# A change to a kernel

A Trainium2 kernel in raw Bass. Each change is traced through the code before it is run; then its result is given, and at the end why.

## The inputs

From the reference program:

~~~python
kernel_name = 'mk_macaron_d1_jaxref_r8_f81ab6'
~~~

The reference program's inputs, by name, type and shape:

~~~text
L0_attn_x: float32 [2, 1024, 128]
L0_attn_ln_g: float32 [2, 128]
L0_attn_ln_b: float32 [2, 128]
L0_attn_W_in: float32 [2, 256, 128]
L0_attn_b_in: float32 [2, 256]
L0_attn_W_h: float32 [2, 128, 128]
L0_attn_b_h: float32 [2, 128]
L0_attn_W_out: float32 [2, 128, 128]
L0_attn_b_out: float32 [2, 128]
L0_ffn_gate_w: float32 [8, 128]
L0_ffn_expert_gate: float32 [8, 352, 128]
L0_ffn_expert_up: float32 [8, 352, 128]
L0_ffn_expert_down: float32 [8, 128, 352]
L0_ffn_shared_gate: float32 [352, 128]
L0_ffn_shared_up: float32 [352, 128]
L0_ffn_shared_down: float32 [128, 352]
~~~

## The kernel

This version passes the check below. Parts that the changes do not touch are left out, as marked.

~~~python
from contextlib import ExitStack
import concourse.bass as bass
from concourse import mybir
F32 = mybir.dt.float32
F16 = mybir.dt.float16
U32 = mybir.dt.uint32
ALU = mybir.AluOpType
ACT = mybir.ActivationFunctionType
AX = mybir.AxisListType
P = 128
STEPS = 64
SEQS = 2
TOK = STEPS * SEQS
# ... lines 14 to 24 stand in the diff
W_SCALE = 64.0
# ... lines 26 to 37 stand in the diff
FFN_IN = dict(
    dve=["stats", "moments", "normed", "low", "top_logit", "total", "inv_total", "top_probs",
         "top_index", "inv_pair"],
    pool=["eps", "rstd", "shifted", "exps", "probs", "pair", "guarded", "weights", "index_f",
          "first", "second", "mix"],
    pe=["turned", "logits"],
    act=["high", "full", "logits_copied"])
class Window:
    def __init__(self, eng, static=None, pair=None, shift=0, products=None,
                 constants=None):
        self.constants = constants
        self.eng, self.static, self.pair, self.shift = eng, static, pair, shift
        self.products = products
    def parity(self, d):
        return (self.static + d) % 2 if self.static is not None else (self.shift + d) % 2
    def tile(self, d):
        return self.static + d if self.static is not None else self.pair * 2 + (self.shift + d)
    def active(self, d, tiles):
        return self.static is None or 0 <= self.static + d < tiles
    def count(self, per, d, c, layer=0):
        if self.static is not None:
            return max(per * (self.static + d) + c, 0)
        if (per, layer) not in self.products:
            self.products[per, layer] = self.pair * (2 * per)
        return self.products[per, layer] + (per * (self.shift + d) + c)
    def apart(self, value):
        if self.static is not None:
# ... lines 65 to 68 left out
class Stage:
    def __init__(self, steps, sems):
        self.steps, self.sem = steps, sems
    def past(self, win, eng, step, d):
        steps = self.steps[eng]
        return win.count(len(steps), d, steps.index(step) + 1)
def macaron(nc, x, ln_g, ln_b, w_in, b_in, b_vh, b_h_row, w_h, w_out, b_out, gate_w, expert_gate,
            expert_up, expert_down, shared_gate, shared_up, shared_down, out):
    T = x.shape[1]
    TILES = T // STEPS
    F = shared_down.shape[0]
    CHUNKS = -(-F // P)
    CH = [min(P, F - c * P) for c in range(CHUNKS)]
    JOBS = FFNS * CHUNKS
    FIRST, LAST = -2, TILES + 2
    LOOP = (4, TILES - 2)
    with ExitStack() as ctx:
        def sb(name, shape, dt=F32):
            return ctx.enter_context(nc.sbuf_tensor(name, shape, dt))
        def sem(name):
            return ctx.enter_context(nc.semaphore(name))
        w32 = [sb(f"w32_{g}", [P, FFNS * F]) for g in range(2)]
        w_hi = [sb(f"w_hi{g}", [P, FFNS * F], F16) for g in range(2)]
        w_lo = [sb(f"w_lo{g}", [P, FFNS * F], F16) for g in range(2)]
        wd = sb("wd", [P, JOBS, P])
        wi = sb("wi", [P, LAYERS, 2 * P])
        wh = sb("wh", [P, LAYERS, P])
        wo = sb("wo", [P, LAYERS, P])
        gw = sb("gw", [P, EXPERTS])
        lng = sb("lng", [P, LAYERS])
        lnb = sb("lnb", [P, LAYERS])
        bu = sb("bu", [P, LAYERS])
        half_bu = sb("half_bu", [P, LAYERS])
        bv_row = sb("bv_row", [P, LAYERS, P])
        bh_row = sb("bh_row", [1, LAYERS, P])
        bo = sb("bo", [P, LAYERS, P])
# ... lines 105 to 110 left out
        acc_a = [sb(f"acc_a{q}", [TOK, P]) for q in range(2)]
        x1 = [sb(f"x1_{q}", [TOK, P]) for q in range(2)]
        x2 = [sb(f"x2_{q}", [TOK, P]) for q in range(2)]
        acc_b = [sb(f"acc_b{q}", [TOK, P]) for q in range(2)]
        xs = [sb(f"xs{q}", [P, 2, 2 * TOK], F16) for q in range(2)]
        comb = {h: [sb(f"comb_{h}{q}", [TOK, EXPERTS]) for q in range(2)] for h in "ab"}
        silu = [sb(f"silu{q}", [P, 2 * TOK]) for q in range(2)]
        hidden = [sb(f"hidden{q}", [P, 2 * TOK]) for q in range(2)]
        y0b = [sb(f"y0b{q}", [TOK, P]) for q in range(2)]
        y1b = [sb(f"y1b{q}", [TOK, P]) for q in range(2)]
# ... lines 121 to 130 stand in the diff
        st = {s: sb(f"st_{s}", [TOK, 6]) for s in ("x", "y0", "y1", "fa", "fb")}
        mv = {s: sb(f"mv_{s}", [TOK, 2]) for s in ("x", "y0", "y1", "fa", "fb")}
        ve = {s: sb(f"ve_{s}", [TOK, 1]) for s in ("x", "y0", "y1", "fa", "fb")}
        rs = {s: sb(f"rs_{s}", [TOK, 1]) for s in ("x", "y0", "y1", "fa", "fb")}
        fn = {h: sb(f"fn_{h}", [TOK, P]) for h in "ab"}
        fT = {h: sb(f"fT_{h}", [P, TOK]) for h in "ab"}
        rt = {h: {n: sb(f"rt_{n}_{h}", [TOK, w], U32 if n == "index" else F32)
                  for n, w in dict(logits=8, top=8, shifted=8, exps=8, total=1, inv=1, probs=8,
                                   ptop=8, index=8, pair=1, guarded=1, ipair=1, weights=2,
                                   index_f=2, first=8, second=8).items()} for h in "ab"}
        zb = [[ctx.enter_context(nc.psum_tensor(f"zb{l}{q}", [P, 512], F32)) for q in range(2)]
              for l in range(LAYERS)]
        gu = [ctx.enter_context(nc.psum_tensor(f"gu{q}", [P, 2, 2 * TOK], F32)) for q in range(2)]
        dn = [ctx.enter_context(nc.psum_tensor(f"dn{q}", [P, 512], F32)) for q in range(2)]
        w_loaded = sem("w_loaded")
        GROUPS = ((0, 1), (1, 1 + EXPERTS // 2), (1 + EXPERTS // 2, FFNS))
        g_loaded = [sem(f"g_loaded{n}") for n in range(len(GROUPS))]
        d_loaded = [sem(f"d_loaded{n}") for n in range(2)]
        x_loaded = sem("x_loaded")
        out_stored = sem("out_stored")
        consts_dve = sem("consts_dve")
        consts_pool = sem("consts_pool")
        hi_made = sem("hi_made")
        lo_made = sem("lo_made")
# ... lines 155 to 161 stand in the diff
        dn_ready = sem("dn_ready")
        acc_done = {h: sem(f"acc_done_{h}") for h in "ab"}
        def stage(name, steps):
            return Stage(steps, {e: sem(f"{name}_{e}") for e, s in steps.items() if s})
        in1, in2, join = stage("in1", IN1), stage("in2", IN2), stage("join", JOIN)
        ffn_in = {h: stage(f"ffn_in_{h}", FFN_IN) for h in "ab"}
        block = ctx.enter_context(nc.Block())
        def windows(eng, run):
            for n in range(FIRST, LOOP[0]):
                run(Window(eng, static=n))
            steps2 = eng.alloc_register(f"steps2_{eng.engine.name}")
            eng.reg_mov(steps2, STEPS * LOOP[0])
            with eng.Fori(LOOP[0] // 2, LOOP[1] // 2) as pair:
                products = {(STEPS, 1): eng.snap(steps2)}
                eng.reg_add(steps2, steps2, 2 * STEPS)
                for shift in range(2):
                    run(Window(eng, pair=pair, shift=shift, products=products,
                               constants=consts_dve))
            for n in range(LOOP[1], LAST + 1):
                run(Window(eng, static=n))
# ... lines 182 to 196 stand in the diff
        def _(sp):
            for dst, src in ((wi, w_in), (wh, w_h), (wo, w_out)):
                sp.dma_start(dst[:], src.rearrange("l d e -> d l e")).then_inc(w_loaded, 16)
            sp.dma_start(gw[:], gate_w).then_inc(w_loaded, 16)
            sp.dma_start(lng[:], ln_g).then_inc(w_loaded, 16)
            sp.dma_start(lnb[:], ln_b).then_inc(w_loaded, 16)
            sp.dma_start(bu[:], b_in).then_inc(w_loaded, 16)
            sp.wait_ge(consts_dve, 1)
            sp.dma_start(bv_row[0:1, :, :], b_vh.rearrange("(a l) d -> a l d", a=1)).then_inc(w_loaded, 16)
            sp.dma_start(bh_row[:], b_h_row.rearrange("(a l) d -> a l d", a=1)).then_inc(w_loaded, 16)
            for l in range(LAYERS):
                sp.dma_start(bo[:, l, :], b_out[l, :].partition_broadcast(P)).then_inc(w_loaded, 16)
            for n, (a, b) in enumerate(GROUPS):
                for g, shared, routed in ((0, shared_gate, expert_gate), (1, shared_up, expert_up)):
                    src = shared if n == 0 else routed[:, (a - 1) * F:(b - 1) * F]
                    sp.dma_start(w32[g][:, a * F:b * F], src).then_inc(g_loaded[n], 16)
            whole = F // P
            wd_v = wd[:].rearrange("p (e c) d -> p e c d", c=CHUNKS)
# ... lines 215 to 217 left out
            sp.dma_start(wd_v[0:CH[-1], 0, CHUNKS - 1, :], shared_down[F - CH[-1]:F, :])\
              .then_inc(d_loaded[0], 16)
            for c in range(CHUNKS):
                sp.dma_start(wd_v[0:CH[c], 1:FFNS, c, :],
                             expert_down[:, c * P:c * P + CH[c], :].rearrange("e p d -> p e d"))\
                  .then_inc(d_loaded[1], 16)
            def window(win):
                d = 2
                if win.active(d, TILES):
                    sp.wait_ge(acc_done["a"], win.apart(win.count(FFNS, 0, 1)))
                    sp.wait_ge(ffn_in["a"].sem["dve"], win.apart(ffn_in["a"].past(win, "dve", "normed", d - 1)))
                    for s in range(SEQS):
                        t = win.tile(d)
                        src = x[s, bass.ds(t * STEPS, STEPS), :]
                        sp.dma_start(x0[win.parity(d)][s:TOK:SEQS, :], src)\
                          .then_inc(x_loaded, 16)
                d = -3
                if win.active(d, TILES):
                    sp.wait_ge(acc_done["b"], win.apart(win.count(FFNS, d, FFNS)))
                    sp.wait_ge(out_stored, win.apart(win.count(32, d, 0)))
                    for s in range(SEQS):
                        t = win.tile(d)
                        dst = out[s, bass.ds(t * STEPS, STEPS), :]
                        sp.dma_start(dst, acc_b[win.parity(d)][s:TOK:SEQS, :])\
                          .then_inc(out_stored, 16)
            windows(sp, window)
            sp.wait_ge(out_stored, 32 * TILES)
        @block.gpsimd
        def _(pool):
# ... lines 247 to 249 left out
            pool.iota(experts[:], pattern=[[1, EXPERTS]], base=0, channel_multiplier=0,
                      allow_small_or_imprecise_dtypes=True).then_inc(consts_pool, 1)
            pool.wait_ge(consts_pool, 4)
            pool.affine_select(out=ident[:], in_=ident[:], compare_op=ALU.not_equal, fill=1.0,
                               base=0, pattern=[[-1, P]], channel_multiplier=1)\
                .then_inc(consts_pool, 1)
            pool.wait_ge(w_loaded, 16 * 11)
            pool.wait_ge(consts_dve, 4)
            def rstd(win, stg, name, d, moments, suffix=""):
                pool.wait_ge(stg.sem["dve"], win.apart(stg.past(win, "dve", moments, d)))
# ... lines 260 to 270 stand in the diff
                pool.tensor_scalar(r["shifted"][:], r["logits"][:], r["top"][:, 0:1], None,
                                       ALU.subtract).then_inc(stg.sem["pool"], 1)
                pool.wait_ge(stg.sem["pool"], win.apart(stg.past(win, "pool", "shifted", d)))
                pool.tensor_tensor(r["exps"][:], euler[:], r["shifted"][:], ALU.pow).then_inc(stg.sem["pool"], 1)
                pool.wait_ge(stg.sem["dve"], win.apart(stg.past(win, "dve", "inv_total", d)))
                pool.tensor_scalar(r["probs"][:], r["exps"][:], r["inv"][:], None, ALU.mult).then_inc(stg.sem["pool"], 1)
                pool.wait_ge(stg.sem["dve"], win.apart(stg.past(win, "dve", "top_probs", d)))
                pool.tensor_tensor(r["pair"][:], r["ptop"][:, 0:1], r["ptop"][:, 1:2], ALU.add).then_inc(stg.sem["pool"], 1)
                pool.wait_ge(stg.sem["pool"], win.apart(stg.past(win, "pool", "pair", d)))
                pool.tensor_scalar(r["guarded"][:], r["pair"][:], GUARD, None, ALU.add).then_inc(stg.sem["pool"], 1)
                pool.wait_ge(stg.sem["dve"], win.apart(stg.past(win, "dve", "inv_pair", d)))
                pool.tensor_scalar(r["weights"][:], r["ptop"][:, 0:2], r["ipair"][:], 0.5,
                                       ALU.mult, ALU.mult).then_inc(stg.sem["pool"], 1)
                pool.tensor_copy(r["index_f"][:], r["index"][:, 0:2]).then_inc(stg.sem["pool"], 1)
                pool.wait_ge(stg.sem["pool"], win.apart(stg.past(win, "pool", "index_f", d)))
                for n, name in enumerate(("first", "second")):
                    pool.tensor_scalar(r[name][:], experts[:], r["index_f"][:, n:n + 1],
                                           r["weights"][:, n:n + 1], ALU.is_equal, ALU.mult).then_inc(stg.sem["pool"], 1)
                pool.wait_ge(stg.sem["pool"], win.apart(stg.past(win, "pool", "second", d)))
                pool.tensor_tensor(comb[h][q][:], r["first"][:], r["second"][:], ALU.add).then_inc(stg.sem["pool"], 1)
            def window(win):
                d = 0
                if win.active(d, TILES):
                    rstd(win, in1, "x", d, "moments_x", "_x")
# ... lines 295 to 307 stand in the diff
                    pool.tensor_copy(x1[win.parity(d)][:], acc_a[win.parity(d)][:]).then_inc(in1.sem["pool"], 1)
                for h, d in (("b", -2), ("a", 2)):
                    if win.active(d, TILES):
                        rstd(win, ffn_in[h], "f" + h, d, "moments")
                        route(win, h, d, win.parity(1))
            windows(pool, window)
        @block.scalar
        def _(act):
            for e in range(FFNS):
                for n, (a, b) in enumerate(GROUPS):
                    if e == a:
                        act.wait_ge(g_loaded[n], 32)
                for g in range(2):
                    act.activation(w_hi[g][:, e * F:(e + 1) * F], w32[g][:, e * F:(e + 1) * F],
                                   ACT.Copy, scale=W_SCALE).then_inc(hi_made, 1)
            act.wait_ge(consts_dve, 4)
            def drive_in(win, stg, l, k, base, d):
                q = win.parity(d)
                if k == base:
# ... lines 327 to 350 stand in the diff
                    if at:
# ... lines 352 to 368 stand in the diff
                        ffn_input(win, "a", k, BASE_FA, 2, zb[0][win.parity(1)])
            windows(act, window)
        @block.vector
        def _(dve):
            for l in range(LAYERS):
# ... lines 374 to 382 stand in the diff
               .then_inc(consts_dve, 1)
            def normalise(dst, src, name):
                return dve.tensor_scalar(dst[:], src[:], mv[name][:, 0:1], rs[name][:, 0:1],
                                         ALU.subtract, ALU.mult)
            def in_1(win, k, d):
                if k == BASE_P0:
                    dve.wait_ge(acc_done["a"], win.count(FFNS, d, FFNS))
                    dve.bn_stats(st["x"][:], acc_a[win.parity(d)][:]).then_inc(in1.sem["dve"], 1)
# ... lines 391 to 421 stand in the diff
                if k == BASE_P2 + 2:
# ... lines 423 to 429 stand in the diff
                    dve.tensor_tensor(x2[win.parity(d)][:], y2[:], x1[win.parity(d)][:], ALU.add).then_inc(join.sem["dve"], 1)
            def ffn_input(win, h, k, base, d):
                stg, r, name = ffn_in[h], rt[h], "f" + h
                src = (x0 if h == "a" else x2)[win.parity(d)]
                if k == base:
                    if h == "a":
                        dve.wait_ge(x_loaded, win.count(32, d, 32))
                    else:
                        dve.wait_ge(join.sem["dve"], join.past(win, "dve", "x", d))
                    dve.bn_stats(st[name][:], src[:]).then_inc(stg.sem["dve"], 1)
# ... lines 440 to 469 stand in the diff
                for g in range(2):
                    dve.wait_ge(hi_made, 2 * e + g + 1)
                    part = slice(e * F, (e + 1) * F)
                    dve.scalar_tensor_tensor(out=w_lo[g][:, part], in0=w32[g][:, part],
                                             scalar=W_SCALE, in1=w_hi[g][:, part], op0=ALU.mult,
# ... lines 475 to 490 stand in the diff
                    else:
                        dve.wait_ge(out_stored, win.count(32, d, 0))
                    ins = dve.scalar_tensor_tensor(
                        out=acc[:], in0=src, scalar=0.5, in1=(x0 if h == "a" else x2)[win.parity(d)][:],
                        op0=ALU.mult, op1=ALU.add)
                else:
                    dve.wait_ge(acc_done[h], win.count(FFNS, d, e))
# ... lines 498 to 541 stand in the diff
                        in_2(win, k, -1)
                    if win.active(-2, TILES):
                        join_x(win, k, -2)
                        ffn_input(win, "b", k, BASE_FB, -2)
                    if win.active(2, TILES):
                        ffn_input(win, "a", k, BASE_FA, 2)
            windows(dve, window)
        @block.tensor
        def _(pe):
            pe.wait_ge(w_loaded, 16 * 11)
            pe.wait_ge(consts_dve, 4)
            pe.wait_ge(consts_pool, 5)
            def project(win, stg, l, k, base, d):
                bank = zb[l][win.parity(d)]
                if k == base:
                    if l == 0 and win.active(d + 1, TILES):
# ... lines 558 to 569 stand in the diff
                if k == base:
                    q = win.parity(d)
# ... lines 572 to 630 stand in the diff
                    if at:
                        d, t = at
                        pd, pt = (d, t - 1) if t else (d - 1, STEPS - 1)
                        if t == 0:
# ... lines 635 to 658 stand in the diff
                    if win.active(2, TILES):
                        ffn_input(win, "a", k, BASE_FA, 2, zb[0][win.parity(1)])
            windows(pe, window)
def kernel(**inputs):
    import numpy as np
    import concourse.bacc as bacc
    from concourse.bass_utils import run_bass_kernel_spmd
    a = {k: np.asarray(v) for k, v in inputs.items()}
    b_in = a["L0_attn_b_in"]
# ... lines 668 to 670 left out
    arrays = dict(
# ... lines 672 to 691 left out
~~~

## The check

Each version is built for the chip and then run in the instruction-level simulator with its race detector on. The run must end, and the outputs must be finite and agree with the reference within bounds. A version can fail by a data race, a semaphore race, a deadlock, NaN or inf, wrong values, a read of memory that it has not written, or a refusal by the build. The simulator fills memory that was never written with NaN and refuses most reads of bytes that still belong to an earlier tile.

## Change 1, to the kernel above

~~~diff
--- before.py
+++ after.py
@@ -14,11 +14,11 @@
 LAYERS = 2
 EXPERTS = 8
 FFNS = 1 + EXPERTS
-START = (13, 24)
+START = (15, 28)
 HALVES = 2 * STEPS
-JOB0 = 2
-JOB = 4
-BASE_P0, BASE_P1, BASE_P2, BASE_FB, BASE_FA = 0, 26, 48, 52, 84
+JOB0 = -10
+SILU, MULTIPLY, DOWN, ACCUMULATE = 4, dict(a=5, b=6), dict(a=7, b=8), dict(a=10, b=11)
+BASE_P0, BASE_P1, BASE_P2, BASE_FB, BASE_FA = 0, 31, 58, 63, 94
 EPS = 1e-5
 GUARD = 1e-20
 X_SCALE = 16.0
@@ -26,12 +26,12 @@
 UNSCALE = 1.0 / (X_SCALE * W_SCALE)
 IN1 = dict(
     dve=["stats_x", "moments_x", "y", "stats_y", "moments_y", "normed"],
-    pool=["eps_x", "rstd_x", "biased", "eps_y", "rstd_y", "gate", "keep", "saved"],
+    pool=["eps_x", "rstd_x", "biased", "eps_y", "rstd_y", "gate", "saved"],
     pe=["turned", "projected"],
     act=["affine", "gate_tanh"])
 IN2 = dict(
     dve=["y", "stats_y", "moments_y", "normed"],
-    pool=["biased", "eps_y", "rstd_y", "gate", "keep"],
+    pool=["biased", "eps_y", "rstd_y", "gate"],
     pe=["read_out", "turned", "projected"],
     act=["affine", "gate_tanh"])
 JOIN = dict(dve=["y", "x"], pool=[], pe=["read_out"], act=[])
@@ -121,10 +121,8 @@
         y0 = sb("y0", [TOK, P])
         y1 = sb("y1", [TOK, P])
         y2 = sb("y2", [TOK, P])
-        hist = [[sb(f"hist{l}{q}", [P, STEPS, 4]) for q in range(2)] for l in range(LAYERS)]
-        gates = [[sb(f"gates{l}{q}", [P, STEPS, 4]) for q in range(2)] for l in range(LAYERS)]
-        keeps = [[sb(f"keeps{l}{q}", [P, TOK]) for q in range(2)] for l in range(LAYERS)]
-        mixin = [sb(f"mixin{l}", [P, 4]) for l in range(LAYERS)]
+        hist = [[sb(f"hist{l}{q}", [P, STEPS, 8]) for q in range(2)] for l in range(LAYERS)]
+        gates = [[sb(f"gates{l}{q}", [P, TOK, 3]) for q in range(2)] for l in range(LAYERS)]
         u_tanh = [sb(f"u_tanh{l}", [P, TOK]) for l in range(LAYERS)]
         xn = [sb(f"xn{l}", [TOK, P]) for l in range(LAYERS)]
         xaT = [sb(f"xaT{l}", [P, TOK]) for l in range(LAYERS)]
@@ -155,7 +153,6 @@
         z_ready = [sem(f"z_ready{l}") for l in range(LAYERS)]
         c_ready = [sem(f"c_ready{l}") for l in range(LAYERS)]
         h_ready = [sem(f"h_ready{l}") for l in range(LAYERS)]
-        k_ready = [sem(f"k_ready{l}") for l in range(LAYERS)]
         gu_ready = sem("gu_ready")
         silu_ready = sem("silu_ready")
         hid_ready = {h: sem(f"hid_ready_{h}") for h in "ab"}
@@ -182,15 +179,17 @@
         def rnn_step(win, l, slot):
             d = -l if slot >= START[l] else -1 - l
             return (d, (slot - START[l]) % STEPS) if win.active(d, TILES) else None
-        def job_at(k, lag):
-            j, r = divmod(k - JOB0 - lag, JOB)
-            return j if r == 0 and 0 <= j < JOBS else None
-        def halves(win):
-            return [(h, d) for h, d in (("a", 1), ("b", -3)) if win.active(d, TILES)]
+        begin = [JOB0 + j * HALVES // JOBS for j in range(JOBS)]
+        def jobs_at(win, k, lag):
+            for w in range(2):
+                if k - w * HALVES - lag in begin and halves(win, w):
+                    yield begin.index(k - w * HALVES - lag), w, halves(win, w)
+        def halves(win, w):
+            return [(h, d) for h, d in (("a", w + 1), ("b", w - 3)) if win.active(d, TILES)]
         def span(on):
             return slice(0 if on[0][0] == "a" else TOK, 2 * TOK if on[-1][0] == "b" else TOK)
-        def odd(buf):
-            return buf[:].rearrange("p t (s z) -> p (t s) z", z=2)[:, :, 1]
+        def state(buf, t):
+            return buf[:, t, 2:6:3]
         cols = {"a": slice(0, TOK), "b": slice(TOK, 2 * TOK)}
         rows = [slice(e * F + c * P, e * F + c * P + CH[c]) for e in range(FFNS) for c in range(CHUNKS)]
         @block.sync
@@ -260,11 +259,10 @@
                 pool.tensor_scalar(ve[name][:], mv[name][:, 1:2], EPS, None, ALU.add).then_inc(stg.sem["pool"], 1)
                 pool.wait_ge(stg.sem["pool"], win.apart(stg.past(win, "pool", "eps" + suffix, d)))
                 pool.tensor_tensor(rs[name][:], ve[name][:], minus_half[:], ALU.pow).then_inc(stg.sem["pool"], 1)
-            def gate_and_keep(win, stg, l, d):
+            def gate_less_one(win, stg, l, d):
                 q = win.parity(d)
                 pool.wait_ge(stg.sem["act"], win.apart(stg.past(win, "act", "gate_tanh", d)))
-                pool.tensor_scalar(odd(gates[l][q]), u_tanh[l][:], 0.5, 0.5, ALU.mult, ALU.add).then_inc(stg.sem["pool"], 1)
-                pool.tensor_scalar(keeps[l][q][:], u_tanh[l][:], -0.5, 0.5, ALU.mult, ALU.add).then_inc(stg.sem["pool"], 1)
+                pool.tensor_scalar(gates[l][q][:, :, 2], u_tanh[l][:], 0.5, -0.5, ALU.mult, ALU.add).then_inc(stg.sem["pool"], 1)
             def route(win, h, d, q):
                 stg, r = ffn_in[h], rt[h]
                 pool.wait_ge(stg.sem["dve"], win.apart(stg.past(win, "dve", "top_logit", d)))
@@ -295,13 +293,13 @@
                     pool.wait_ge(in1.sem["dve"], win.apart(in1.past(win, "dve", "y", d)))
                     pool.tensor_tensor(y0b[win.parity(d)][:], y0[:], bo[:, 0, :], ALU.add).then_inc(in1.sem["pool"], 1)
                     rstd(win, in1, "y0", d, "moments_y", "_y")
-                    gate_and_keep(win, in1, 0, d)
+                    gate_less_one(win, in1, 0, d)
                 d = -1
                 if win.active(d, TILES):
                     pool.wait_ge(in2.sem["dve"], win.apart(in2.past(win, "dve", "y", d)))
                     pool.tensor_tensor(y1b[win.parity(d)][:], y1[:], bo[:, 1, :], ALU.add).then_inc(in2.sem["pool"], 1)
                     rstd(win, in2, "y1", d, "moments_y", "_y")
-                    gate_and_keep(win, in2, 1, d)
+                    gate_less_one(win, in2, 1, d)
                 d = 0
                 if win.active(d, TILES):
                     pool.wait_ge(join.sem["dve"], win.apart(join.past(win, "dve", "x", d - 2)))
@@ -327,24 +325,23 @@
                     act.wait_ge(stg.sem["pe"], stg.past(win, "pe", "turned", d))
                     act.activation(xaT[l][:], zb[l][q][:, 3 * TOK:4 * TOK], ACT.Identity,
                                        scale=lng[:, l:l + 1], bias=lnb[:, l:l + 1]).then_inc(stg.sem["act"], 1)
-                if k == base + 4:
+                if k == base + 6:
                     act.wait_ge(stg.sem["pe"], stg.past(win, "pe", "projected", d))
                     act.activation(u_tanh[l][:], zb[l][q][:, TOK:2 * TOK], ACT.Tanh, scale=0.5,
                                        bias=half_bu[:, l:l + 1]).then_inc(stg.sem["act"], 1)
             def ffn_input(win, h, k, base, d, bank):
                 stg = ffn_in[h]
-                if k == base + 9:
+                if k == base + 12:
                     act.wait_ge(stg.sem["pe"], stg.past(win, "pe", "turned", d))
                     act.activation(xs[win.parity(1)][:, 0, cols[h]], bank[:, 3 * TOK:4 * TOK],
                                        ACT.Copy, scale=X_SCALE).then_inc(stg.sem["act"], 1)
-                if k == base + 10:
+                if k == base + 13:
                     act.activation(fT[h][:], bank[:, 3 * TOK:4 * TOK], ACT.Copy).then_inc(stg.sem["act"], 1)
-                if k == base + 12:
+                if k == base + 17:
                     act.wait_ge(stg.sem["pe"], stg.past(win, "pe", "logits", d))
                     act.activation(rt[h]["logits"][:], bank[:, 2 * TOK:2 * TOK + EXPERTS],
                                        ACT.Copy).then_inc(stg.sem["act"], 1)
             def window(win):
-                on = halves(win)
                 for k in range(HALVES):
                     l = k % 2
                     at = rnn_step(win, l, k // 2)
@@ -352,17 +349,20 @@
                         d, t = at
                         act.wait_ge(z_ready[l], win.count(STEPS, d, t + 1, l))
                         z = zb[l][win.parity(d)][:, SEQS * t:SEQS * (t + 1)]
-                        act.activation(mixin[l][:, 0:4:2], z, ACT.Tanh).then_inc(c_ready[l], 1)
-                    j = job_at(k, 2)
-                    if j is not None and on:
+                        pd, pt = (d, t - 1) if t else (d - 1, STEPS - 1)
+                        act.activation(
+                            hist[l][win.parity(pd)][:, pt, :][:, 2:8].rearrange("p (s c) -> p s c", c=3)[:, :, 1:3],
+                            z.unsqueeze(2).to_broadcast([P, SEQS, 2]), ACT.Tanh, scale=-1.0)\
+                           .then_inc(c_ready[l], 1)
+                    for j, w, on in jobs_at(win, k, SILU):
                         n, c = CH[j % CHUNKS], span(on)
-                        act.wait_ge(gu_ready, win.count(JOBS, 1, j + 1))
+                        act.wait_ge(gu_ready, win.count(JOBS, w + 1, j + 1))
                         act.activation(silu[j % 2][0:n, c], gu[j % 2][0:n, 0, c], ACT.Silu,
                                        scale=UNSCALE).then_inc(silu_ready, 1)
                     if win.active(0, TILES):
-                        drive_in(win, in1, 0, k, BASE_P0 + 17, 0)
+                        drive_in(win, in1, 0, k, BASE_P0 + 19, 0)
                     if win.active(-1, TILES):
-                        drive_in(win, in2, 1, k, BASE_P1 + 12, -1)
+                        drive_in(win, in2, 1, k, BASE_P1 + 16, -1)
                     if win.active(-2, TILES):
                         ffn_input(win, "b", k, BASE_FB, -2, zb[1][win.parity(-2)])
                     if win.active(2, TILES):
@@ -374,9 +374,11 @@
                 for q in range(2):
                     dve.memset(gates[l][q][:], 0.0)
                     dve.memset(hist[l][q][:], 0.0)
-                dve.memset(mixin[l][:], 0.0)
             dve.memset(bv_row[:], 0.0).then_inc(consts_dve, 1)
             dve.memset(ones[:], 1.0).then_inc(consts_dve, 1)
+            for l in range(LAYERS):
+                for q in range(2):
+                    dve.memset(gates[l][q][:, :, 1], 1.0)
             dve.wait_ge(w_loaded, 16 * 11)
             dve.tensor_scalar(half_bu[:], bu[:], 0.5, None, ALU.mult).then_inc(consts_dve, 1)
             dve.tensor_tensor(bv_row[0:1, :, :], bv_row[0:1, :, :], bh_row[:], ALU.add)\
@@ -391,31 +393,31 @@
                 if k == BASE_P0 + 1:
                     dve.wait_ge(in1.sem["dve"], win.apart(in1.past(win, "dve", "stats_x", d)))
                     dve.bn_aggr(mv["x"][:], st["x"][:]).then_inc(in1.sem["dve"], 1)
-                if k == BASE_P0 + 7:
+                if k == BASE_P0 + 8:
                     dve.wait_ge(in1.sem["pool"], in1.past(win, "pool", "rstd_x", d))
                     normalise(y0, acc_a[win.parity(d)], "x").then_inc(in1.sem["dve"], 1)
-                if k == BASE_P0 + 8:
+                if k == BASE_P0 + 9:
                     dve.wait_ge(in1.sem["dve"], in1.past(win, "dve", "y", d))
                     dve.bn_stats(st["y0"][:], y0[:]).then_inc(in1.sem["dve"], 1)
-                if k == BASE_P0 + 9:
+                if k == BASE_P0 + 10:
                     dve.wait_ge(in1.sem["dve"], win.apart(in1.past(win, "dve", "stats_y", d)))
                     dve.bn_aggr(mv["y0"][:], st["y0"][:]).then_inc(in1.sem["dve"], 1)
-                if k == BASE_P0 + 15:
+                if k == BASE_P0 + 16:
                     dve.wait_ge(in1.sem["pool"], in1.past(win, "pool", "rstd_y", d))
                     normalise(xn[0], y0, "y0").then_inc(in1.sem["dve"], 1)
             def in_2(win, k, d):
-                if k == BASE_P1 + 2:
+                if k == BASE_P1 + 3:
                     dve.wait_ge(in2.sem["pe"], in2.past(win, "pe", "read_out", d))
                     dve.wait_ge(in1.sem["pool"], in1.past(win, "pool", "biased", d))
                     dve.tensor_tensor(y1[:], zb[1][win.parity(d)][:, 2 * TOK:3 * TOK],
-                                          y0b[win.parity(d)][:], ALU.add).then_inc(in2.sem["dve"], 1)
-                if k == BASE_P1 + 3:
+                                      y0b[win.parity(d)][:], ALU.add).then_inc(in2.sem["dve"], 1)
+                if k == BASE_P1 + 4:
                     dve.wait_ge(in2.sem["dve"], in2.past(win, "dve", "y", d))
                     dve.bn_stats(st["y1"][:], y1[:]).then_inc(in2.sem["dve"], 1)
-                if k == BASE_P1 + 4:
+                if k == BASE_P1 + 5:
                     dve.wait_ge(in2.sem["dve"], win.apart(in2.past(win, "dve", "stats_y", d)))
                     dve.bn_aggr(mv["y1"][:], st["y1"][:]).then_inc(in2.sem["dve"], 1)
-                if k == BASE_P1 + 10:
+                if k == BASE_P1 + 12:
                     dve.wait_ge(in2.sem["pool"], in2.past(win, "pool", "rstd_y", d))
                     normalise(xn[1], y1, "y1").then_inc(in2.sem["dve"], 1)
             def join_x(win, k, d):
@@ -423,7 +425,7 @@
                     dve.wait_ge(join.sem["pe"], join.past(win, "pe", "read_out", d))
                     dve.wait_ge(in2.sem["pool"], in2.past(win, "pool", "biased", d))
                     dve.tensor_tensor(y2[:], zb[1][win.parity(d)][:, 2 * TOK:3 * TOK],
-                                          y1b[win.parity(d)][:], ALU.add).then_inc(join.sem["dve"], 1)
+                                      y1b[win.parity(d)][:], ALU.add).then_inc(join.sem["dve"], 1)
                 if k == BASE_P2 + 3:
                     dve.wait_ge(join.sem["dve"], join.past(win, "dve", "y", d))
                     dve.wait_ge(in1.sem["pool"], in1.past(win, "pool", "saved", d))
@@ -440,30 +442,30 @@
                 if k == base + 1:
                     dve.wait_ge(stg.sem["dve"], win.apart(stg.past(win, "dve", "stats", d)))
                     dve.bn_aggr(mv[name][:], st[name][:]).then_inc(stg.sem["dve"], 1)
-                if k == base + 7:
+                if k == base + 8:
                     dve.wait_ge(stg.sem["pool"], stg.past(win, "pool", "rstd", d))
                     normalise(fn[h], src, name).then_inc(stg.sem["dve"], 1)
-                if k == base + 12:
+                if k == base + 15:
                     dve.wait_ge(stg.sem["act"], stg.past(win, "act", "full", d))
                     dve.scalar_tensor_tensor(
                         out=xs[win.parity(1)][:, 1, cols[h]], in0=fT[h][:], scalar=X_SCALE,
                         in1=xs[win.parity(1)][:, 0, cols[h]], op0=ALU.mult, op1=ALU.subtract).then_inc(stg.sem["dve"], 1)
-                if k == base + 14:
+                if k == base + 18:
                     dve.wait_ge(stg.sem["act"], win.apart(stg.past(win, "act", "logits_copied", d)))
                     dve.max(r["top"][:], r["logits"][:]).then_inc(stg.sem["dve"], 1)
-                if k == base + 21:
+                if k == base + 25:
                     dve.wait_ge(stg.sem["pool"], stg.past(win, "pool", "exps", d))
                     dve.tensor_reduce(r["total"][:], r["exps"][:], AX.X, ALU.add).then_inc(stg.sem["dve"], 1)
-                if k == base + 22:
+                if k == base + 26:
                     dve.wait_ge(stg.sem["dve"], stg.past(win, "dve", "total", d))
                     dve.reciprocal(r["inv"][:], r["total"][:]).then_inc(stg.sem["dve"], 1)
-                if k == base + 24:
+                if k == base + 28:
                     dve.wait_ge(stg.sem["pool"], win.apart(stg.past(win, "pool", "probs", d)))
                     dve.max(r["ptop"][:], r["probs"][:]).then_inc(stg.sem["dve"], 1)
-                if k == base + 25:
+                if k == base + 29:
                     dve.wait_ge(stg.sem["dve"], win.apart(stg.past(win, "dve", "top_probs", d)))
                     dve.max_index(r["index"][:], r["ptop"][:], r["probs"][:]).then_inc(stg.sem["dve"], 1)
-                if k == base + 28:
+                if k == base + 32:
                     dve.wait_ge(stg.sem["pool"], stg.past(win, "pool", "guarded", d))
                     dve.reciprocal(r["ipair"][:], r["guarded"][:]).then_inc(stg.sem["dve"], 1)
             def split_low(e):
@@ -475,16 +477,16 @@
                                              op1=ALU.subtract).then_inc(lo_made, 1)
             for e in range(FFNS):
                 split_low(e)
-            def multiply(win, h, d, j):
+            def multiply(win, h, w, j):
                 n, c = CH[j % CHUNKS], cols[h]
-                dve.wait_ge(silu_ready, win.count(JOBS, 1, j + 1))
+                dve.wait_ge(silu_ready, win.count(JOBS, w + 1, j + 1))
                 dve.scalar_tensor_tensor(out=hidden[j % 2][0:n, c], in0=gu[j % 2][0:n, 1, c],
                                          scalar=UNSCALE, in1=silu[j % 2][0:n, c], op0=ALU.mult,
                                          op1=ALU.mult).then_inc(hid_ready[h], 1)
-            def accumulate(win, h, d, e):
-                src = dn[win.parity(e)][:, cols[h]]
+            def accumulate(win, h, w, d, e):
+                src = dn[win.parity(w + e)][:, cols[h]]
                 acc = (acc_a if h == "a" else acc_b)[win.parity(d)]
-                dve.wait_ge(dn_ready, win.count(FFNS, 1, e + 1))
+                dve.wait_ge(dn_ready, win.count(FFNS, w + 1, e + 1))
                 if e == 0:
                     if h == "a":
                         dve.wait_ge(in1.sem["pool"], in1.past(win, "pool", "saved", d - 2))
@@ -498,44 +500,36 @@
                     if e == 1:
                         dve.wait_ge(ffn_in[h].sem["pool"], ffn_in[h].past(win, "pool", "mix", d))
                     ins = dve.scalar_tensor_tensor(
-                        out=acc[:], in0=src, scalar=comb[h][win.parity(0)][:, e - 1:e], in1=acc[:],
+                        out=acc[:], in0=src, scalar=comb[h][win.parity(w)][:, e - 1:e], in1=acc[:],
                         op0=ALU.mult, op1=ALU.add)
                 ins.then_inc(acc_done[h], 1)
             def window(win):
-                on = halves(win)
                 for k in range(HALVES):
                     l = k % 2
                     at = rnn_step(win, l, k // 2)
                     if at:
                         d, t = at
                         q = win.parity(d)
+                        pd, pt = (d, t - 1) if t else (d - 1, STEPS - 1)
                         dve.wait_ge(c_ready[l], win.count(STEPS, d, t + 1, l))
-                        if win.static is not None and win.static + d == 0 and t == 0:
-                            dve.wait_ge((in1, in2)[l].sem["pool"], (in1, in2)[l].past(win, "pool", "keep", d))
-                        dve.wait_ge(k_ready[l], win.count(STEPS, d, t, l))
-                        dve.tensor_tensor_scan(out=hist[l][q][:, t, :], data0=gates[l][q][:, t, :],
-                                               data1=mixin[l][:], initial=0.0, op0=ALU.mult,
-                                               op1=ALU.add).then_inc(h_ready[l], 1)
-                        nd, nt = (d, t + 1) if t + 1 < STEPS else (d + 1, 0)
-                        if win.active(nd, TILES):
-                            if nt == 0:
-                                dve.wait_ge((in1, in2)[l].sem["pool"], (in1, in2)[l].past(win, "pool", "keep", nd))
-                            dve.wait_ge(h_ready[l], win.count(STEPS, d, t + 1, l))
-                            dve.tensor_tensor(mixin[l][:, 1:4:2], hist[l][q][:, t, 1:4:2],
-                                              keeps[l][win.parity(nd)][:, SEQS * nt:SEQS * (nt + 1)], ALU.mult)\
-                               .then_inc(k_ready[l], 1)
-                    for h, lag in (("a", 3), ("b", 4)):
-                        j = job_at(k, lag)
-                        if j is not None:
+                        if t == 0:
+                            dve.wait_ge((in1, in2)[l].sem["pool"], (in1, in2)[l].past(win, "pool", "gate", d))
+                        dve.wait_ge(h_ready[l], win.count(STEPS, d, t, l))
+                        dve.tensor_tensor_scan(
+                            out=hist[l][q][:, t, 0:6],
+                            data0=gates[l][q][:, SEQS * t:SEQS * (t + 1), :].rearrange("p s c -> p (s c)"),
+                            data1=hist[l][win.parity(pd)][:, pt, 2:8],
+                            initial=0.0, op0=ALU.mult, op1=ALU.subtract).then_inc(h_ready[l], 1)
+                    for h in "ab":
+                        for j, w, on in jobs_at(win, k, MULTIPLY[h]):
                             for hh, d in on:
                                 if hh == h:
-                                    multiply(win, h, d, j)
-                    for h, lag in (("a", 2 * JOB + 1), ("b", 2 * JOB + 2)):
-                        j = job_at(k, lag)
-                        if j is not None and j % CHUNKS == CHUNKS - 1:
+                                    multiply(win, h, w, j)
+                    for h in "ab":
+                        for j, w, on in jobs_at(win, k, ACCUMULATE[h]):
                             for hh, d in on:
-                                if hh == h:
-                                    accumulate(win, h, d, j // CHUNKS)
+                                if hh == h and j % CHUNKS == CHUNKS - 1:
+                                    accumulate(win, h, w, d, j // CHUNKS)
                     if win.active(0, TILES):
                         in_1(win, k, 0)
                     if win.active(-1, TILES):
@@ -558,12 +552,14 @@
                         pe.wait_ge(ffn_in["a"].sem["act"], ffn_in["a"].past(win, "act", "logits_copied", d + 1))
                     pe.wait_ge(stg.sem["dve"], stg.past(win, "dve", "normed", d))
                     pe.transpose(bank[:, 3 * TOK:4 * TOK], xn[l][:], ident[:]).then_inc(stg.sem["pe"], 1)
-                if k == base + 2:
+                if k == base + 3:
                     pe.wait_ge(stg.sem["act"], stg.past(win, "act", "affine", d))
                     pe.matmul(bank[:, 0:TOK], wi[:, l, P:2 * P], xaT[l][:], start=True, stop=False,
                               skip_group_check=True)
+                if k == base + 4:
                     pe.matmul(bank[:, 0:TOK], bv_row[:, l, :], ones[:], start=False, stop=False,
                               skip_group_check=True)
+                if k == base + 5:
                     pe.matmul(bank[:, TOK:2 * TOK], wi[:, l, 0:P], xaT[l][:], start=False, stop=True,
                                   skip_group_check=True).then_inc(stg.sem["pe"], 1)
             def read_out(win, stg, l, k, base, d):
@@ -572,59 +568,57 @@
                     if l == 0:
                         pe.wait_ge(ffn_in["b"].sem["act"], ffn_in["b"].past(win, "act", "logits_copied", d - 2))
                     pe.wait_ge(h_ready[l], win.count(STEPS, d, STEPS, l))
-                    pe.matmul(zb[1][q][:, 2 * TOK:3 * TOK], odd(hist[l][q]), wo[:, l, :], start=True, stop=True,
+                    pe.matmul(zb[1][q][:, 2 * TOK:3 * TOK], state(hist[l][q], slice(0, STEPS)), wo[:, l, :], start=True, stop=True,
                                   skip_group_check=True).then_inc(stg.sem["pe"], 1)
             def ffn_input(win, h, k, base, d, bank):
                 stg = ffn_in[h]
-                if k == base + 8:
+                if k == base + 10:
                     pe.wait_ge(stg.sem["dve"], stg.past(win, "dve", "normed", d))
                     pe.transpose(bank[:, 3 * TOK:4 * TOK], fn[h][:], ident[:]).then_inc(stg.sem["pe"], 1)
-                if k == base + 11:
+                if k == base + 15:
                     pe.wait_ge(stg.sem["act"], stg.past(win, "act", "full", d))
                     pe.matmul(bank[:, 2 * TOK:2 * TOK + EXPERTS], fT[h][:], gw[:], start=True,
                                   stop=True, skip_group_check=True).then_inc(stg.sem["pe"], 1)
-            def gate_or_up(win, on, j, g):
+            def gate_or_up(win, on, w, j, g, passes):
                 e, ch = divmod(j, CHUNKS)
                 n, c, q = CH[ch], span(on), j % 2
-                src = xs[win.parity(0)]
-                if g == 0:
-                    for h, d in (("a", 1), ("b", -3)):
+                src = xs[win.parity(w)]
+                if g == 0 and 0 in passes:
+                    for h, d in (("a", w + 1), ("b", w - 3)):
                         if win.active(d, TILES) or (j < 2 and win.static + d == TILES):
                             pe.wait_ge(hid_ready[h], win.count(JOBS, d, max(j - 1, 0)))
                     if j == 0:
                         for h, d in on:
                             pe.wait_ge(ffn_in[h].sem["dve"], ffn_in[h].past(win, "dve", "low", d))
-                    if win.static == -1:
-                        pe.wait_ge(lo_made, 2 * e + 2)
+                if win.static is not None and win.static + w == -1 and 0 in passes:
+                    pe.wait_ge(lo_made, 2 * e + 2)
                 dst = gu[q][0:n, g, c]
                 r = rows[j]
-                pe.matmul(dst, w_hi[g][:, r], src[:, 0, c], start=(g == 0), stop=False,
-                          skip_group_check=True)
-                pe.matmul(dst, w_hi[g][:, r], src[:, 1, c], start=False, stop=False,
-                          skip_group_check=True)
-                last = pe.matmul(dst, w_lo[g][:, r], src[:, 0, c], start=False, stop=True,
-                                 skip_group_check=True)
-                if g == 1:
-                    last.then_inc(gu_ready, 1)
-            def down(win, on, j, h):
+                products = ((w_hi, 0), (w_hi, 1), (w_lo, 0))
+                for p in passes:
+                    part, low = products[p]
+                    mm = pe.matmul(dst, part[g][:, r], src[:, low, c], start=(g == 0 and p == 0),
+                                   stop=(p == 2), skip_group_check=True)
+                if g == 1 and 2 in passes:
+                    mm.then_inc(gu_ready, 1)
+            def down(win, on, w, j, h):
                 e, ch = divmod(j, CHUNKS)
                 n, first, last = CH[ch], on[0][0], on[-1][0]
                 if h == first and ch == 0:
-                    if win.static == -1 and e < 2:
+                    if win.static is not None and win.static + w == -1 and e < 2:
                         pe.wait_ge(d_loaded[e], 16 * (2 if e == 0 else CHUNKS))
-                    for hh, d in (("a", 1), ("b", -3)):
+                    for hh, d in (("a", w + 1), ("b", w - 3)):
                         if win.active(d, TILES) or (e < 2 and win.static + d == TILES):
                             pe.wait_ge(acc_done[hh], win.count(FFNS, d, e - 1))
                 for hh, d in on:
                     if hh == h:
                         pe.wait_ge(hid_ready[h], win.count(JOBS, d, j + 1))
-                        mm = pe.matmul(dn[win.parity(e)][:, cols[h]], hidden[j % 2][0:n, cols[h]],
+                        mm = pe.matmul(dn[win.parity(w + e)][:, cols[h]], hidden[j % 2][0:n, cols[h]],
                                        wd[0:n, j, :], start=(ch == 0 and h == first),
                                        stop=(ch == CHUNKS - 1), skip_group_check=True)
                         if ch == CHUNKS - 1 and h == last:
                             mm.then_inc(dn_ready, 1)
             def window(win):
-                on = halves(win)
                 for k in range(HALVES):
                     l = k % 2
                     at = rnn_step(win, l, k // 2)
@@ -635,24 +629,19 @@
                             pe.wait_ge((in1, in2)[l].sem["act"], (in1, in2)[l].past(win, "act", "gate_tanh", d))
                         pe.wait_ge(h_ready[l], win.count(STEPS, d, t, l))
                         z = zb[l][win.parity(d)][:, SEQS * t:SEQS * (t + 1)]
-                        pe.matmul(z, wh[:, l, :], hist[l][win.parity(pd)][:, pt, 1:4:2], start=False,
+                        pe.matmul(z, wh[:, l, :], state(hist[l][win.parity(pd)], pt), start=False,
                                   stop=True, skip_group_check=True).then_inc(z_ready[l], 1)
-                    if on:
-                        j = job_at(k, 0)
-                        if j is not None:
-                            gate_or_up(win, on, j, 0)
-                        j = job_at(k, 1)
-                        if j is not None:
-                            gate_or_up(win, on, j, 1)
-                        for h, lag in (("a", JOB + 2), ("b", JOB + 3)):
-                            j = job_at(k, lag)
-                            if j is not None:
-                                down(win, on, j, h)
+                    for lag, g, passes in ((0, 0, (0, 1)), (1, 0, (2,)), (2, 1, (0, 1)), (3, 1, (2,))):
+                        for j, w, on in jobs_at(win, k, lag):
+                            gate_or_up(win, on, w, j, g, passes)
+                    for h in "ab":
+                        for j, w, on in jobs_at(win, k, DOWN[h]):
+                            down(win, on, w, j, h)
                     if win.active(0, TILES):
-                        project(win, in1, 0, k, BASE_P0 + 16, 0)
+                        project(win, in1, 0, k, BASE_P0 + 18, 0)
                     if win.active(-1, TILES):
                         read_out(win, in2, 0, k, BASE_P1, -1)
-                        project(win, in2, 1, k, BASE_P1 + 11, -1)
+                        project(win, in2, 1, k, BASE_P1 + 15, -1)
                     if win.active(-2, TILES):
                         read_out(win, join, 1, k, BASE_P2, -2)
                         ffn_input(win, "b", k, BASE_FB, -2, zb[1][win.parity(-2)])
~~~

### Trace

1. The diff in order.
- Constants: `START = (15, 28)`, `JOB0 = -10`, lags SILU 4, MULTIPLY a5/b6, DOWN a7/b8, ACCUMULATE a10/b11, bases 0, 31, 58, 63, 94.
- Stage lists drop `keep`.
- `hist` becomes `[P, 64, 8]`, `gates` `[P, 128, 3]`; `keeps`, `mixin` and `k_ready` go.
- `jobs_at` and `halves(win, w)` let one window start the next window's FFN jobs; `state` picks columns 2 and 5.
- Pool: `gate_less_one` writes gates column 2.
- ACT: tanh(-z) goes into `hist` of the previous step; offsets move.
- DVE: gates column 1 is set to 1.0; one scan per step; offsets move; jobs take `w`.
- PE: the projection and the three products are split over several k; `xs`, `dn` parity and waits use `w`.

2. Does the new scan compute the same state? ACT writes `[:, 2:8]`, viewed as (s c) with c=3, part `[1:3]`: columns 3, 4, 6, 7, each -c. `data1` is then h0, -c0, -c0, h1, -c1, -c1. `data0` per token is 0, 1, g-1. Multiply then subtract: -h; c-h; (g-1)(c-h)+c = gc+(1-g)h. The results land in columns 2 and 5, which `buf[:, t, 2:6:3]` reads. The arithmetic agrees.

3. Who initialises these bytes? `hist` and `gates` are memset to 0 before `bv_row`. The 1.0 memset precedes the third and fourth `consts_dve` increments, and ACT, Pool and PE wait for 4. Tile 0, t=0 reads slot 63 of the other parity, which is zero. The two gate memsets share one engine; the Trainium skill says VectorE is strict FIFO, and hist11, `bv_row` and `ones` lie between.

4. Is the ACT write ordered with the scan? It waits `z_ready` t+1, whose matmul waited `h_ready` t, so scan t-1 has finished with slot pt. Scan t waits `c_ready` t+1 and `h_ready` t. `read_out` reads only columns 2 and 5, which ACT never touches. Closed by `pe.wait_ge(h_ready[l], ...)`.

5. The removed `k_ready` and `keep` waits: their buffers are gone. The gate wait now stands at every t == 0 in the scan. Pool reaches it after ACT k=25 (layer 0) and k=53 (layer 1); the scans need it at k=30 and k=57. No cycle there.

6. Recurrence ends: layer 0 at slot 14, k=28, read out at 31; layer 1 at slot 27, k=55, read out at 58. The start=True matmuls go to banks whose tile is finished or not yet projected. The "a" routing ends at 94+32=126, inside the window.

7. Job schedule. CHUNKS comes from F. The old timing, 2+4(JOBS-1)+10 below 128, allows at most 29 jobs, so CHUNKS is at most 3. The wait count `max(j - 1, 0)` is what an odd JOBS needs, because the last job and job 0 then share `gu[0]`; with an even JOBS the clamp is not needed. The old 4-step spacing also suits 27. So JOBS = 27 is the likely case (9 is the other odd one).

8. Run it for 27: `begin` = -10, -6, -1, 4, 8, ... and for j=26, 26*128//27 = 123, giving 113. Next-window job 0 is met at k = 118 with w=1. Every event falls in exactly one window: begin+lag below 0 is w=1, otherwise w=0; the largest is 113+11=124.

9. Does job 0 at k=118 ask for something that comes later? `gate_or_up` with g=0 and pass 0 does `pe.wait_ge(hid_ready[h], win.count(JOBS, d, max(j - 1, 0)))`. For h="b", w=1, d=-2, in window n=3, tile 1 is active: the value is 27*1+0 = 27. That is every "b" job of tile 0, which runs in window 3 as w=0 (d=-3).

10. Who makes the 27th increment? `multiply` for b, j=26, at DVE k = 113+6 = 119. In DVE k=119 the RNN step comes first: l=1, slot 59, d=-1, t=31, `dve.wait_ge(c_ready[l], ...)`. ACT posts that at its own k=119 after `act.wait_ge(z_ready[l], ...)`. PE posts that `z_ready` in its k=119 body, which lies behind the wait of k=118 in PE program order.

11. The cycle: PE k=118 waits `hid_ready["b"]` ≥ 27; DVE k=119 waits `c_ready[1]`; ACT k=119 waits `z_ready[1]`; PE k=119 has not been issued. Can PE pass the wait? The Trainium skill (TensorE) has only LDWEIGHTS pulled ahead, with MATMULs in program order, so a queued semaphore wait is not overtaken by a later matmul. Is the layer 1 step present? In window 3, tile 2 with t=31 is active unless TILES is tiny, and `LOOP = (4, TILES - 2)` speaks for many tiles.

12. Do earlier windows escape? In n=-1, 0, 1 only "a" matters: its job 26 multiply is at k=118, in n=0 and 1 after a DVE step whose z PE has already issued ahead of its jobs, and in n=-1 no recurrence runs. In n=2, b's value is 27*0 = 0. So n=3 is the first block, in the static prologue.

13. Other job counts: the distance from last job to next job 0 is ceil(128/JOBS): 5 for 27, 8 for 18, 15 for 9. Only below 6 does the b lag cross k=118. With CHUNKS 1 or 2 this cycle vanishes.

14. Remaining places. `dn[parity(w+e)]`: e=0 of window n+1 uses the bank of e=7 of window n, guarded by `acc_done` at e-1 = -1, accumulated well before. `comb` parity(w): accumulates begin at k ≥ 0, so w=0, matching Pool's parity(1) of the window before. `xs[parity(1)]`, written at k=75..109, was last read in the previous window (113+3). `gu_ready` count with w+1 tallies from window -1. The lo_made and d_loaded waits move with `w`. No race is found.

15. Weighing. The recurrence rewrite is sound. The fault is the j=0 wait, which needs a multiply one k later than PE's own position, closing a cycle over PE, DVE and ACT in window 3. It holds on every schedule if JOBS is 27, as the clamp and the old spacing indicate. Forecast: a deadlock; the doubt is F. Forecast: a deadlock; the doubt is the unprinted F.

Verdict before the run: it deadlocks (chance of passing: 17 in 100).

### Result

The version was refused by the build.

~~~text
AssertionError: matmul: the stationary operand (lhsT) lowers to [[512, 128], [8, 64], [3, 2]], which must be a [K, M] pattern with exactly one free dimension (got 3 dims including the partition dim); slice or rearrange lhsT so its free dims merge (the compiler back end: "RHS AP can only have one free dimension")
  line 650, in _: windows(pe, window)
  line 168, in windows: run(Window(eng, static=n))
  line 643, in window: read_out(win, in2, 0, k, BASE_P1, -1)
  line 571, in read_out: pe.matmul(zb[1][q][:, 2 * TOK:3 * TOK], state(hist[l][q], slice(0, STEPS)), wo[:, l, :], start=True, stop=True,
~~~

## Trying a fix

The build refuses `read_out`'s stationary operand. Its steps are 8 per row and 3 between the two states of a row (columns 2 and 5); 128 tokens need one step, so a row must be twice the state spacing. `[P, STEPS, 8]` with `2:6:3` set this off; the old `odd` had 4 and 2. Six columns would make a scan write columns that its own `data1` still reads. Groups of five fit: states at 2 and 7, negated candidates at 3, 4, 8, 9, and zero gates in the two padding positions. Steps 9 to 11 also found a cycle, likely with 27 jobs: PE k=118 waits for DVE k=119. `MULTIPLY` b=5 moves that multiply to 118, behind a step PE has already issued. `DOWN` b=7 then puts job 26's read of `hidden[0]` before the `gu_ready` that admits job 0's write, also where no recurrence runs.

~~~diff
--- before.py
+++ after.py
@@ -18,5 +18,5 @@
 HALVES = 2 * STEPS
 JOB0 = -10
-SILU, MULTIPLY, DOWN, ACCUMULATE = 4, dict(a=5, b=6), dict(a=7, b=8), dict(a=10, b=11)
+SILU, MULTIPLY, DOWN, ACCUMULATE = 4, dict(a=5, b=5), dict(a=7, b=7), dict(a=10, b=11)
 BASE_P0, BASE_P1, BASE_P2, BASE_FB, BASE_FA = 0, 31, 58, 63, 94
 EPS = 1e-5
@@ -122,6 +122,6 @@
         y1 = sb("y1", [TOK, P])
         y2 = sb("y2", [TOK, P])
-        hist = [[sb(f"hist{l}{q}", [P, STEPS, 8]) for q in range(2)] for l in range(LAYERS)]
-        gates = [[sb(f"gates{l}{q}", [P, TOK, 3]) for q in range(2)] for l in range(LAYERS)]
+        hist = [[sb(f"hist{l}{q}", [P, STEPS, 10]) for q in range(2)] for l in range(LAYERS)]
+        gates = [[sb(f"gates{l}{q}", [P, TOK, 5]) for q in range(2)] for l in range(LAYERS)]
         u_tanh = [sb(f"u_tanh{l}", [P, TOK]) for l in range(LAYERS)]
         xn = [sb(f"xn{l}", [TOK, P]) for l in range(LAYERS)]
@@ -189,6 +189,6 @@
         def span(on):
             return slice(0 if on[0][0] == "a" else TOK, 2 * TOK if on[-1][0] == "b" else TOK)
-        def state(buf, t):
-            return buf[:, t, 2:6:3]
+        def state(buf, first, last):
+            return buf[:].rearrange("p t (s c) -> p (t s) c", c=5)[:, first:last, 2]
         cols = {"a": slice(0, TOK), "b": slice(TOK, 2 * TOK)}
         rows = [slice(e * F + c * P, e * F + c * P + CH[c]) for e in range(FFNS) for c in range(CHUNKS)]
@@ -352,5 +352,5 @@
                         pd, pt = (d, t - 1) if t else (d - 1, STEPS - 1)
                         act.activation(
-                            hist[l][win.parity(pd)][:, pt, :][:, 2:8].rearrange("p (s c) -> p s c", c=3)[:, :, 1:3],
+                            hist[l][win.parity(pd)][:, pt, :].rearrange("p (s c) -> p s c", c=5)[:, :, 3:5],
                             z.unsqueeze(2).to_broadcast([P, SEQS, 2]), ACT.Tanh, scale=-1.0)\
                            .then_inc(c_ready[l], 1)
@@ -517,7 +517,7 @@
                         dve.wait_ge(h_ready[l], win.count(STEPS, d, t, l))
                         dve.tensor_tensor_scan(
-                            out=hist[l][q][:, t, 0:6],
-                            data0=gates[l][q][:, SEQS * t:SEQS * (t + 1), :].rearrange("p s c -> p (s c)"),
-                            data1=hist[l][win.parity(pd)][:, pt, 2:8],
+                            out=hist[l][q][:, t, 0:8],
+                            data0=gates[l][q][:, SEQS * t:SEQS * (t + 1), :].rearrange("p s c -> p (s c)")[:, 0:8],
+                            data1=hist[l][win.parity(pd)][:, pt, 2:10],
                             initial=0.0, op0=ALU.mult, op1=ALU.subtract).then_inc(h_ready[l], 1)
                     for h in "ab":
@@ -569,5 +569,5 @@
                         pe.wait_ge(ffn_in["b"].sem["act"], ffn_in["b"].past(win, "act", "logits_copied", d - 2))
                     pe.wait_ge(h_ready[l], win.count(STEPS, d, STEPS, l))
-                    pe.matmul(zb[1][q][:, 2 * TOK:3 * TOK], state(hist[l][q], slice(0, STEPS)), wo[:, l, :], start=True, stop=True,
+                    pe.matmul(zb[1][q][:, 2 * TOK:3 * TOK], state(hist[l][q], 0, TOK), wo[:, l, :], start=True, stop=True,
                                   skip_group_check=True).then_inc(stg.sem["pe"], 1)
             def ffn_input(win, h, k, base, d, bank):
@@ -630,5 +630,5 @@
                         pe.wait_ge(h_ready[l], win.count(STEPS, d, t, l))
                         z = zb[l][win.parity(d)][:, SEQS * t:SEQS * (t + 1)]
-                        pe.matmul(z, wh[:, l, :], state(hist[l][win.parity(pd)], pt), start=False,
+                        pe.matmul(z, wh[:, l, :], state(hist[l][win.parity(pd)], SEQS * pt, SEQS * (pt + 1)), start=False,
                                   stop=True, skip_group_check=True).then_inc(z_ready[l], 1)
                     for lag, g, passes in ((0, 0, (0, 1)), (1, 0, (2,)), (2, 1, (0, 1)), (3, 1, (2,))):
~~~

The 128 states now lie at step 5, so both matmuls take one free dimension. The scan stays one contiguous run of eight; its padding is finite, and the following zero gate clears it. The four `hist` and four `gates` buffers add 6 KiB per partition, which likely fits. The earlier b lags open the cycle of steps 9 to 11. What remains is a hidden count or race, chiefly ACT's candidate columns beside `read_out`'s state columns if overlap is judged by range. Chance of passing: 62 in 100.

The patched version failed with a data race.

~~~text
RaceCondition: Single-core race (core 0)
WRITE(gates00) without proper synchronization with prior op WRITE(gates00) which is DVE instruction #1, but this WRITE is only synchronized with DVE instructions through #0.
Prior Instruction I-4501 : DVE Memset out=[dt.float32@gates00_set:[[640, 128], [1, 640]]] mode=Const constant=0 
Current Instruction I-4511 : DVE Memset out=[dt.float32@gates00_set+1:[[640, 128], [5, 128]]] mode=Const constant=1065353216 
~~~

### A second try, on top of the first

The operand refusal is gone; the first try's regrouping built and ran, and the race detector now reports a fault that the refusal hid. Both named instructions are DVE memsets of `gates00`: the prior one, #1, fills all 640 elements with 0; the current one writes 1.0 (1065353216 as bits) at offset 1, step 5, 128 times. The second is synchronized with DVE only through #0, so nothing makes it wait for #1. Step 3 trusted engine order; issue order on DVE does not order two overlapping writes. The change set this off by adding the second loop of memsets; the other three `gates` buffers have the same slip. The increments of `bv_row` and `ones` follow every zero fill, so one wait for `consts_dve` 2 before that loop covers all four. The later 3 and 4 then follow the wait.

~~~diff
--- before.py
+++ after.py
@@ -377,4 +377,5 @@
             dve.memset(bv_row[:], 0.0).then_inc(consts_dve, 1)
             dve.memset(ones[:], 1.0).then_inc(consts_dve, 1)
+            dve.wait_ge(consts_dve, 2)
             for l in range(LAYERS):
                 for q in range(2):
~~~

The wait needs only the two increments that DVE has already issued, so it cannot deadlock, and it puts the zero fills before the 1.0 fills. The 1.0 fills precede increments 3 and 4, which ACT and Pool await, so scans and gate writes follow them. The risk left is a race or stall that the stop in the set-up hid: the overlap of `read_out` with candidate writes, or a count in the moved job waits. Chance of passing: 68 in 100.

The patched version passed the check.

The run confirms both patches together under the check; the version was not run on a chip. Five-column groups and the wait cure the two reported faults. `consts_dve` 1 would do: the 2 also waits for `ones`. "built and ran" says too much: the race stopped the run in the set-up. `MULTIPLY` and `DOWN` were never tested alone, rest on a guess at F, and give up the stagger of "b" behind "a".

## Why change 1 failed

The rule comes from the first message: `lhsT` must be a [K, M] pattern "with exactly one free dimension", so inner step times inner count must equal the outer step, and 2 × 3 is 6. Before the change `odd` met it with 2 × 2 = 4.

The race report gives the second rule: of two overlapping writes by DVE, the later needs a wait or an explicit drain that covers the earlier, since queue order alone does not count as synchronization. The kernel before the change filled each `gates` buffer once in the set-up, and its later writer, Pool, waited for `consts_dve` 4.

On a chip. The build refuses this version, so no program exists and nothing reaches a chip.

The trace in hindsight. Steps 2 and 4 missed the refusal. Step 2 noted that `buf[:, t, 2:6:3]` reads columns 2 and 5 and closed on the arithmetic; step 4 looked at `read_out` only for ordering. Neither wrote out the pattern of the new stationary operand of `pe.matmul`, though the printed `[P, STEPS, 8]` and `2:6:3` suffice. Step 15 then called the recurrence rewrite sound.

Step 3 closed the overlapping `gates` memsets on strict FIFO, which is issue order, and on the instructions between them; the second run reports exactly that pair as a race. The Trainium skill's VectorE page warns that order on the engine does not make even a same-engine read-after-write safe.

The deadlock of steps 9 to 11 was not run, and its JOBS = 27 is inferred. The patched version removes it if it is there: job 26's "b" multiply moves to k = 118, behind a recurrence step whose matmul PE issues before its wait. The pass does not show that the cycle was real. Step 9 also places every "b" job of tile 0 in window 3, but job 0's "b" multiply already runs in window 2, at k = 124 with w = 1; the count of 27 stands.

To carry over. When a change alters the layout behind a matmul's stationary operand, write its [step, count] list and check that the free dimensions merge into one: inner step times inner count must equal the outer step. When it adds a second DVE write over the same bytes, find the wait or the explicit drain that covers the first, even though one engine issues both.
